# A change to a kernel

A Trainium2 kernel in Tile for eight cores. Each change is traced through the code before it is run; then its result is given, and at the end why.

## The inputs

From the reference program:

~~~python
kernel_name = 'mk_conv_preact_d1_conv_nhwc256_90a124'
_drawn_inputs = setup_float32
def setup_float32(seed: int = 0):
    np.random.seed(seed)
    _w = jnp.asarray
    def _rec_inputs():
        import jax
        import jax.numpy as jnp
        _gk = jax.random.key(0)
        x = -0.0003929 + 0.9999 * jax.random.normal(jax.random.fold_in(_gk, 1), (16, 64, 64, 256), jnp.float32)
        return x
    x = _rec_inputs()
    def _L0_conv_setup():
        import jax, jax.numpy as jnp
        import numpy as np
        B, H, W, C = (16, 64, 64, 256)
        key = jax.random.key(0)
        k1, k2, k3 = jax.random.split(key, 3)
        x = jax.random.normal(k1, (B, H, W, C), dtype=jnp.float32)
        W_qkv = jax.random.normal(k2, (C, 3 * C), dtype=jnp.float32) / np.sqrt(C)
        W_out = jax.random.normal(k3, (C, C), dtype=jnp.float32) / np.sqrt(C)
        b_out = jnp.zeros((C,), dtype=jnp.float32)
        return {'x': x, 'W_qkv': W_qkv, 'W_out': W_out, 'b_out': b_out}
    _L0_conv_all = _L0_conv_setup()
    _L0_conv_in = {k: v for k, v in _L0_conv_all.items() if k in ('W_qkv', 'W_out', 'b_out', )}
    del _L0_conv_all
    return {
        "x": x,
        "L0_conv_W_qkv": _L0_conv_in["W_qkv"],
        "L0_conv_W_out": _L0_conv_in["W_out"],
        "L0_conv_b_out": _L0_conv_in["b_out"],
    }
def setup_float32(seed=0):
    import zlib
    import numpy as np
    out = dict(_drawn_inputs(seed))
    spreads = {'L0_conv_b_out': (0.0, 0.1)}
    factors = {}
    for name, (base, spread) in spreads.items():
        noise = np.random.default_rng([zlib.crc32(name.encode()), seed]).standard_normal(out[name].shape)
        drawn = base * np.exp(spread * noise) if base else spread * noise
        out[name] = jnp.asarray(drawn.astype(out[name].dtype))
    for name, factor in factors.items():
        out[name] = (out[name] * factor).astype(out[name].dtype)
    return out
def setup_inputs():
    return {k: jnp.asarray(v).astype(jnp.bfloat16) for k, v in setup_float32(0).items()}
~~~

## The kernel

This version passes the check below.

~~~python
import re
import ml_dtypes
import numpy as np
from concourse import bass, mybir
from concourse.libnrt import PhysicalAddress, logical_to_physical_core_id
from concourse.replica_groups import get_dma_mask_from_physical
GROUPS = [list(range(8))]
WAVES = [4] * 8
LAND = 6
HALVES = 2
PIECES = tuple((i, i + 1) for i in range(7))
DEPTH = 4
BF = mybir.dt.bfloat16
F32 = mybir.dt.float32
ALU = mybir.AluOpType
ACTF = mybir.ActivationFunctionType
WARM = 15
LO, HI = 1e-20, 1e20
def _order():
    o = []
    text = """d0 warm tr00 tr01 x3 wa x3 sa0 s0 g0 tr10 x2 tr11 x3 d1 h100 bprep0 wb x2 w0 h101 b11 k00 sa1 k01 tr20 s1 g1 t00
        t01 send0 y0 d2 bprep1 w1 tr21 k10 bpreq0 b20 k11 b21 c00 c10 c20 ca0 t10 sa2 s2 g2 c30 t11 fh000 cb0 fh010 fh001
        send1 o000 bprep2 fh011 o001 f01 w2 z000 tr30 o010 k20 o011 z001 bpreq1 tr31 c01 c11 k21 h300 h301 c21 bpreq2 t20 h310 c31
        t21 send2 z010 z011 h311 sa3 ca1 cb1 f10 s3 g3 o10 f11 o11 tr40 bprep3 w3 c02 c12 z10 h400 tr41 h401"""
    last = len(WAVES) - 1
    for i in range(2, last + 1):
        p, n, q, u = i - 1, i + 1, i + 2, i + 3
        text += f" k{n}0" * (n <= last) + f" c0{i}" * (i > 2) + f" h{q}10 h{q}11 sa{q}" * (q <= last) + f" k{n}1" * (n <= last)
        text += f" c1{i}" * (i > 2) + " q" * (i == last) + f" s{q} g{q}" * (q <= last) + f" tr{u}0" * (u <= last)
        text += f" c2{i}" + f" bpreq{n} t{n}0" * (n <= last) + f" c3{i}" + f" t{n}1 send{n}" * (n <= last)
        text += f" h{u}00 h{u}01" * (u <= last) + f" z{p}1 ca{i} cb{i}" + f" bprep{q} w{q}" * (q <= last)
        text += f" f{i}0 o{i}0 f{i}1" + f" tr{u}1" * (u <= last) + f" o{i}1"
        text += f" z{i}0"
    text += f" v z{last}1 end"
    for s in text.split():
        m = re.fullmatch(r"(warm|end|wa|wb|sa|ca|cb|fh|send|bprep|bpreq|tr|c|[ktfodbxwhsgzyqvp])(\d*)", s)
        name, digits = m.groups()
        if name == "c":
            name, digits = "c" + digits[0], digits[1:]
        o.append((name, int(digits)) if name == "x" else (name, *(int(d) for d in digits)))
    return o
ORDER = _order()
def input_shard_spec():
    return {}
def _phys(arm, rank):
    chip0 = arm.logical - arm.logical % 8
    return logical_to_physical_core_id(chip0 + rank, arm.node_id_4, trn_type="TRN2")
def _fallback(tc, xrows, orows, *, ident, gmat, wqkv, wqT, wvo, wqs, bout, ones, ident2):
    nc = tc.nc
    X = mybir.AxisListType.X
    with (
        tc.sbuf_pool(name="fx", bufs=1) as fx,
        tc.sbuf_pool(name="fs", bufs=2) as fs,
        tc.psum_pool(name="fp", bufs=2) as fp,
        tc.psum_pool(name="fT", bufs=1) as fT,
        tc.For_i(0, 16, 1) as b,
    ):
        xt = fx.tile([128, 32, 258], BF, name="fxt")
        xT = fx.tile([128, 2, 4096], BF, name="fxT")
        kT = fx.tile([128, 2, 4096], F32, name="fkT")
        eT = fx.tile([128, 2, 4096], BF, name="feT")
        ex = fx.tile([128, 32, 256], BF, name="fex")
        res = fx.tile([128, 32, 256], BF, name="fres")
        nc.vector.memset(xt[:, :, 255:257], 1.0)
        nc.sync.dma_start(
            out=xt[:, :, 0:256], in_=xrows[bass.ds(b * 4096, 4096), :].rearrange("(p t) c -> p t c", t=32)
        )
        for j in range(32):
            ps = fp.tile([128, 2, 128], BF, name="fa")
            for cc in range(2):
                nc.tensor.transpose(ps[:, cc, :], xt[:, j, cc * 128 : (cc + 1) * 128], ident[:])
            nc.scalar.copy(xT[:, :, j * 128 : (j + 1) * 128], ps[:])
        bs = fs.tile([128, 2, 8, 6], F32, name="fbs")
        st = fs.tile([128, 2, 3], F32, name="fst")
        gst = fs.tile([128, 2, 3], F32, name="fgst")
        a = fs.tile([128, 2], F32, name="fa2")
        for cc in range(2):
            for h in range(8):
                nc.vector.bn_stats(bs[:, cc, h, :], xT[:, cc, h * 512 : (h + 1) * 512])
            nc.vector.bn_aggr(st[:, cc, 0:2], bs[:, cc, :, :].rearrange("p k s -> p (k s)"))
        nc.vector.tensor_tensor(st[:, :, 2], st[:, :, 0], st[:, :, 0], ALU.mult)
        ps = fp.tile([128, 2, 3], F32, name="fb")
        nc.tensor.matmul(
            ps[:].rearrange("p c s -> p (c s)"), lhsT=gmat[:], rhs=st[:].rearrange("p c s -> p (c s)"),
            start=True, stop=True,
        )
        nc.vector.tensor_copy(gst[:], ps[:])
        nc.vector.tensor_tensor(a[:], gst[:, :, 0], gst[:, :, 0], ALU.mult)
        nc.vector.tensor_tensor(a[:], gst[:, :, 2], a[:], ALU.subtract)
        nc.vector.tensor_tensor(a[:], gst[:, :, 1], a[:], ALU.add)
        nc.vector.tensor_scalar(a[:], a[:], 0.0, 1e-5, ALU.max, ALU.add)
        nc.scalar.activation(a[:], a[:], ACTF.Ln)
        nc.scalar.activation(a[:], a[:], ACTF.Exp, scale=-0.5)
        wk = fs.tile([128, 2, 256], BF, name="fwk")
        nm = fs.tile([128, 2], F32, name="fnm")
        mb = fs.tile([128, 2, 2], BF, name="fmb")
        bw = fs.tile([128, 2, 256], F32, name="fbw")
        nc.vector.tensor_scalar(nm[:], gst[:, :, 0], -1.0, None, ALU.mult)
        nc.vector.tensor_copy(mb[:, :, 0], gst[:, :, 0])
        nc.vector.tensor_scalar(mb[:, :, 1], mb[:, :, 0], -1.0, None, ALU.mult)
        for cc in range(2):
            nc.vector.tensor_scalar(wk[:, cc, :], wqkv[:, cc, 256:512], a[:, cc : cc + 1], None, ALU.mult)
            nc.vector.tensor_scalar(bw[:, cc, :], wqs[:], nm[:, cc : cc + 1], a[:, cc : cc + 1], ALU.mult, ALU.mult)
        mx = fs.tile([128, 2, 9], F32, name="fmx")
        for dc in range(2):
            for h in range(8):
                ps = fp.tile([128, 512], F32, name="fb")
                for cc in range(2):
                    nc.tensor.matmul(
                        ps[:], lhsT=wk[:, cc, dc * 128 : (dc + 1) * 128], rhs=xT[:, cc, h * 512 : (h + 1) * 512],
                        start=cc == 0, stop=cc == 1,
                    )
                nc.vector.tensor_copy(kT[:, dc, h * 512 : (h + 1) * 512], ps[:])
                nc.vector.reduce_max(mx[:, dc, h : h + 1], kT[:, dc, h * 512 : (h + 1) * 512], X)
            nc.vector.reduce_max(mx[:, dc, 8:9], mx[:, dc, 0:8], X)
            nc.vector.tensor_scalar(mx[:, dc, 8:9], mx[:, dc, 8:9], -1.0, None, ALU.mult)
            for h in range(8):
                nc.scalar.activation(
                    eT[:, dc, h * 512 : (h + 1) * 512], kT[:, dc, h * 512 : (h + 1) * 512], ACTF.Exp,
                    bias=mx[:, dc, 8:9],
                )
        for j in range(32):
            ps = fp.tile([128, 2, 128], BF, name="fa")
            for dc in range(2):
                nc.tensor.transpose(ps[:, dc, :], eT[:, dc, j * 128 : (j + 1) * 128], ident[:])
            nc.scalar.copy(ex[:, j, :].rearrange("p (d f) -> p d f", d=2), ps[:])
        rc = fs.tile([128, 2], F32, name="frc")
        tn = fs.tile([128, 2, 256], BF, name="ftn")
        for dc in range(2):
            T = fT.tile([128, 257], F32, name=f"fT{dc}")
            for j in range(32):
                nc.tensor.matmul(
                    T[:], lhsT=ex[:, j, dc * 128 : (dc + 1) * 128], rhs=xt[:, j, 0:257], start=j == 0, stop=j == 31
                )
            nc.vector.reciprocal(rc[:, dc : dc + 1], T[:, 256:257])
            nc.vector.tensor_scalar(tn[:, dc, :], T[:, 0:256], rc[:, dc : dc + 1], None, ALU.mult)
        rt = fs.tile([128, 2, 256], BF, name="frt")
        m2 = fs.tile([128, 2, 256], BF, name="fm2")
        bias = fs.tile([128, 256], F32, name="fbias")
        ps = fp.tile([128, 2, 256], F32, name="fb")
        for cc in range(2):
            for dc in range(2):
                nc.tensor.matmul(
                    ps[:, cc, :], lhsT=tn[:, dc, cc * 128 : (cc + 1) * 128], rhs=wqT[:, dc, :],
                    start=dc == 0, stop=dc == 1,
                )
        for cc in range(2):
            nc.vector.scalar_tensor_tensor(rt[:, cc, :], ps[:, cc, :], a[:, cc : cc + 1], bw[:, cc, :], ALU.mult, ALU.add)
        ps = fp.tile([128, 2, 256], F32, name="fb")
        for qc in range(2):
            for cc in range(2):
                nc.tensor.matmul(
                    ps[:, qc, :], lhsT=rt[:, cc, qc * 128 : (qc + 1) * 128], rhs=wvo[:, cc, :],
                    start=cc == 0, stop=cc == 1,
                )
        for qc in range(2):
            nc.vector.scalar_tensor_tensor(
                m2[:, qc, :], ps[:, qc, :], a[:, qc : qc + 1], ident2[:, qc, :], ALU.mult, ALU.add
            )
        ps = fp.tile([128, 256], F32, name="fb")
        nc.tensor.matmul(ps[:], lhsT=ones[0:1, 0:128], rhs=bout[:], start=True, stop=False)
        for i, rhs in ((0, ident2), (1, m2)):
            for qc in range(2):
                nc.tensor.matmul(
                    ps[:], lhsT=mb[:, qc, i : i + 1].to_broadcast([128, 128]), rhs=rhs[:, qc, :],
                    start=False, stop=i == 1 and qc == 1,
                )
        nc.scalar.copy(bias[:], ps[:])
        for j in range(32):
            ps = fp.tile([128, 256], F32, name="fb")
            for cc in range(2):
                nc.tensor.matmul(
                    ps[:], lhsT=xT[:, cc, j * 128 : (j + 1) * 128], rhs=m2[:, cc, :], start=cc == 0, stop=cc == 1
                )
            nc.vector.tensor_tensor(res[:, j, :], ps[:], bias[:], ALU.add)
        nc.sync.dma_start(
            out=orows[bass.ds(b * 4096, 4096), :].rearrange("(p t) c -> p t c", t=32), in_=res[:]
        )
def kernel(tc, ins, outs):
    nc = tc.nc
    x = ins["x"]
    out = outs[0]
    xrows = x.rearrange("b h w c -> (b h w) c")
    orows = out.rearrange("b h w c -> (b h w) c")
    pid = nc.sync.partition_id()
    gs = sorted({g for g in WAVES})
    ident_np = np.eye(128, dtype=np.float32).astype(ml_dtypes.bfloat16)
    g_np = np.kron(np.eye(16), np.ones((8, 8)) / 8.0).astype(np.float32)
    sel_np = np.zeros((8, 48, 4 * len(gs)), np.float32)
    for gi, g in enumerate(gs):
        for p in range(8):
            for r in range(8):
                if r // g == p // g:
                    for s in range(6):
                        sel_np[p, r * 6 + s, gi * 4 + s // 3 * 2 + min(s % 3, 1)] = 1.0 / g
    ident_d = nc.inline_tensor(ident_np, name="ident_c")
    g_d = nc.inline_tensor(g_np, name="gmat_c")
    sel_d = nc.inline_tensor(sel_np.reshape(8 * 48, 4 * len(gs)), name="sel_c")
    waves = []
    b0 = 0
    for g in WAVES:
        waves.append((g, b0, 4096 // g, 8 // g))
        b0 += 8 // g
    assert b0 == 16
    wave_first = []
    n = 0
    for g, b, n_w, nch in waves:
        wave_first.append(n)
        n += nch
    nw = len(waves)
    E = mybir.EngineType
    with tc.sbuf_pool(name="const", bufs=1) as cp:
        ident = cp.tile([128, 128], BF, name="ident")
        gmat = cp.tile([128, 128], F32, name="gmat")
        wqkv = cp.tile([128, 2, 768], BF, name="wqkv")
        wout = cp.tile([128, 2, 256], BF, name="wout")
        sel = cp.tile([48, 4 * len(gs)], F32, name="sel")
        bout = cp.tile([1, 256], BF, name="bout")
        ones = cp.tile([128, 512], BF, name="ones")
        ident2 = cp.tile([128, 2, 256], BF, name="ident2")
        wqT = cp.tile([128, 2, 256], BF, name="wqT")
        wvT = cp.tile([128, 2, 256], BF, name="wvT")
        wvo = cp.tile([128, 2, 256], BF, name="wvo")
        wqs = cp.tile([128, 256], F32, name="wqs")
        flag = cp.tile([1, 1], mybir.dt.int32, name="flag")
        with (
            tc.sbuf_pool(name="big", bufs=1) as bp,
            tc.sbuf_pool(name="xp", bufs=16) as xp,
            tc.sbuf_pool(name="xq", bufs=7) as xq,
            tc.sbuf_pool(name="wp", bufs=2) as wp,
            tc.sbuf_pool(name="ep", bufs=2) as ep,
            tc.sbuf_pool(name="op", bufs=4) as op,
            tc.psum_pool(name="pt", bufs=2) as pt,
            tc.psum_pool(name="pm", bufs=2) as pm,
            tc.psum_pool(name="pT", bufs=1) as pT,
        ):
            stl = [bp.tile([48, 128], F32, name=f"stl{w}") for w in range(nw)]
            tls = [
                bp.tile([128, g - 1, 2, 257], BF, name=f"tl{w}") if g > 1 else None
                for w, (g, b, n_w, nch) in enumerate(waves)
            ]
            lands = [bp.tile([128, 7, 1024], BF, name=f"land{i}") for i in range(LAND)]
            rland = bp.tile([128, 16], F32, name="rland")
            rall = bp.tile([128, 16], F32, name="rall")
            nc.gpsimd.memset(rland[:], 1.0)
            shared = [t[:] for t in (rland, *stl, *(t for t in tls if t is not None), *lands)]
            scratch = nc.dram_tensor("gate_scratch", [nw, 2], BF)
            xn, xT = [], []
            def load_chunk(w, k):
                g, b, n_w, nch = waves[w]
                t = xp.tile([128, 4, 258], BF, name="xn")
                nc.gpsimd.memset(t[:, :, 255:257], 1.0)
                src = xrows[bass.ds(pid * n_w + (b * 4096 + k * 512), 512), :]
                nc.sync.dma_start(out=t[:, :, 0:256], in_=src.rearrange("(p t) c -> p t c", t=4))
                xn.append(t)
            def load(i):
                if i == 0:
                    nc.scalar.dma_start(out=ident[:], in_=ident_d[:, :])
                    nc.scalar.dma_start(out=gmat[:], in_=g_d[:, :])
                    load_chunk(0, 0)
                    load_chunk(0, 1)
                    nc.sync.dma_start(out=wqkv[:], in_=ins["L0_conv_W_qkv"].rearrange("(c p) d -> p c d", p=128))
                    nc.sync.dma_start(out=sel[:], in_=sel_d[bass.ds(pid * 48, 48), :])
                    nc.sync.dma_start(out=wout[:], in_=ins["L0_conv_W_out"].rearrange("(c p) d -> p c d", p=128))
                    load_chunk(1, 0)
                    load_chunk(1, 1)
                    load_chunk(2, 0)
                    load_chunk(2, 1)
                    nc.sync.dma_start(out=bout[:], in_=ins["L0_conv_b_out"].rearrange("(o c) -> o c", o=1))
                    nc.gpsimd.memset(ident2[:], 0.0)
                    for c in range(2):
                        nc.gpsimd.tensor_copy(ident2[:, c, c * 128 : (c + 1) * 128], ident[:])
                else:
                    rest = [(w, k) for w in (range(3, 4) if i == 1 else range(4, nw)) for k in range(waves[w][3])]
                    for w, k in rest:
                        load_chunk(w, k)
            curT = []
            st_w = {}
            def new_T(first=False):
                T = [pT.tile([128, 512], F32, name=f"T{i}") for i in range(2)]
                if not first:
                    curT[:] = T
                    return T
                nc.tensor.matmul(
                    T[0][:, 257:512], lhsT=ones[:, 0:128], rhs=ones[:, 0:255], start=True, stop=True, skip_group_check=True
                )
                curT[:] = T
                return T
            def fill(n):
                for i in range(n):
                    nc.tensor.matmul(
                        curT[0][:, 257:512], lhsT=ones[:, 0:128], rhs=ones[:, 0:255], start=False, stop=True,
                        skip_group_check=True,
                    )
            def warm():
                nc.vector.memset(ones[:], 1.0)
                st_w[0] = {"T": new_T(True)}
                fill(WARM)
            def weights():
                for off, dst in ((0, wqT), (512, wvT)):
                    ps = pt.tile([128, 2, 256], BF, name="ptx")
                    for dc in range(2):
                        for cc in range(2):
                            nc.tensor.transpose(
                                ps[:, dc, cc * 128 : (cc + 1) * 128],
                                wqkv[:, cc, off + dc * 128 : off + (dc + 1) * 128],
                                ident[:],
                            )
                    nc.scalar.copy(dst[:], ps[:])
            def weights_b():
                ps = pt.tile([128, 2, 256], F32, name="ptx")
                for cc in range(2):
                    for ec in range(2):
                        nc.tensor.matmul(
                            ps[:, cc, :], lhsT=wvT[:, ec, cc * 128 : (cc + 1) * 128], rhs=wout[:, ec, :],
                            start=ec == 0, stop=ec == 1,
                        )
                nc.scalar.copy(wvo[:], ps[:])
                ps = pt.tile([128, 2, 256], F32, name="ptx")
                for dc in range(2):
                    nc.tensor.matmul(ps[:, 0, :], lhsT=ones[:, 0:128], rhs=wqT[:, dc, :], start=dc == 0, stop=dc == 1)
                nc.scalar.copy(wqs[:], ps[:, 0, :])
            bss = {}
            def tr(w, k):
                g, b, n_w, nch = waves[w]
                if k == 0:
                    bss[w] = wp.tile([128, 2, nch, 6], F32, name="bs")
                t = xn[wave_first[w] + k]
                tt = xq.tile([128, 2, 512], BF, name="xT")
                xT.append(tt)
                if w == 0:
                    for cc in range(2):
                        ps = pm.tile([128, 512], BF, name="mm") if k else pt.tile([128, 512], BF, name="ptx")
                        for j in range(4):
                            nc.tensor.transpose(
                                ps[:, j * 128 : (j + 1) * 128], t[:, j, cc * 128 : (cc + 1) * 128], ident[:]
                            )
                        nc.vector.bn_stats(bss[w][:, cc, k, :], ps[:])
                        nc.scalar.copy(tt[:, cc, :], ps[:])
                    return
                ps = pt.tile([128, 2, 512], BF, name="ptx")
                for j in range(4):
                    for cc in range(2):
                        nc.tensor.transpose(
                            ps[:, cc, j * 128 : (j + 1) * 128], t[:, j, cc * 128 : (cc + 1) * 128], ident[:]
                        )
                nc.scalar.copy(tt[:], ps[:])
            def bn_half(w, k, cc):
                nc.vector.bn_stats(bss[w][:, cc, k, :], xT[wave_first[w] + k][:, cc, :])
            def bn(w, k):
                tt = xT[wave_first[w] + k]
                for cc in range(2):
                    nc.vector.bn_stats(bss[w][:, cc, k, :], tt[:, cc, :])
            st_ps, st_x = {}, {}
            def stat_aggr(w):
                st = wp.tile([128, 2, 3], F32, name="st")
                for cc in range(2):
                    nc.vector.bn_aggr(st[:, cc, 0:2], bss[w][:, cc, :, :].rearrange("p k s -> p (k s)"))
                nc.vector.tensor_tensor(st[:, :, 2], st[:, :, 0], st[:, :, 0], ALU.mult)
                st_ps[w] = st
            def stat(w):
                st = st_ps[w]
                ps = curT[1][0:6, 260:388] if w not in (0, 2) else pm.tile([6, 128], F32, name="mm")
                nc.tensor.matmul(
                    ps[:], lhsT=st[:].rearrange("p c s -> p (c s)"), rhs=gmat[:], start=True, stop=True, skip_group_check=True
                )
                st_ps[w] = ps
            def stat_send(w):
                ps = st_ps[w]
                stx = wp.tile([6, 128], F32, name="stx")
                st_x[w] = stx
                nc.vector.tensor_copy(stx[:], ps[:])
                inc = cc_.remote_dma_broadcast_einops(
                    stl[w][:], stx[:], remote_sem=sem_st[w], repeat="R p f -> S (R p) f"
                )
                cc_.wait_inc(sem_st[w], inc, acquire=[stl[w][:]])
            def bprep(w):
                gi = gs.index(waves[w][0])
                ps = curT[1][:, 400:404].rearrange("p (c s) -> p c s", c=2) if w else pm.tile([128, 2, 2], F32, name="mm")
                nc.tensor.matmul(
                    ps[:].rearrange("p c s -> p (c s)"), lhsT=stl[w][:], rhs=sel[:, gi * 4 : gi * 4 + 4],
                    start=True, stop=True, skip_group_check=True,
                )
                gst = wp.tile([128, 2, 2], F32, name="gst")
                a = wp.tile([128, 2], F32, name="a")
                nc.vector.tensor_copy(gst[:], ps[:])
                nc.vector.tensor_tensor(a[:], gst[:, :, 0], gst[:, :, 0], ALU.mult)
                nc.vector.tensor_tensor(a[:], ps[:, :, 1], a[:], ALU.subtract)
                nc.vector.tensor_scalar(a[:], a[:], 0.0, 1e-5, ALU.max, ALU.add)
                nc.scalar.activation(a[:], a[:], ACTF.Ln)
                nc.scalar.activation(a[:], a[:], ACTF.Exp, scale=-0.5)
                st_w.setdefault(w, {}).update(gst=gst, a=a)
            def wscale(w):
                a = st_w[w]["a"]
                wk = wp.tile([128, 2, 256], BF, name="wk")
                for cc in range(2):
                    if w > 1:
                        nc.scalar.activation(wk[:, cc, :], wqkv[:, cc, 256:512], ACTF.Copy, scale=a[:, cc : cc + 1])
                    else:
                        nc.vector.tensor_scalar(wk[:, cc, :], wqkv[:, cc, 256:512], a[:, cc : cc + 1], None, ALU.mult)
                st_w[w]["wk"] = wk
            def bprep2(w):
                d = st_w[w]
                mb = wp.tile([128, 2, 2], BF, name="mb")
                bw = wp.tile([128, 2, 256], F32, name="bw")
                nm = wp.tile([128, 2], F32, name="nm")
                for cc in range(2):
                    nc.scalar.activation(nm[:, cc : cc + 1], d["gst"][:, cc, 0:1], ACTF.Copy, scale=d["a"][:, cc : cc + 1])
                nc.scalar.copy(mb[:, 0, :], d["gst"][:, :, 0])
                nc.scalar.activation(mb[:, 1, :], mb[:, 0, :], ACTF.Copy, scale=-1.0)
                for cc in range(2):
                    nc.scalar.activation(bw[:, cc, :], wqs[:], ACTF.Copy, scale=nm[:, cc : cc + 1])
                d.update(mb=mb, bw=bw)
            es = {}
            def kmm(w, k):
                tt, wk = xT[wave_first[w] + k], st_w[w]["wk"]
                kp = pm.tile([128, 4, 256], F32, name="mm")
                for j in range(4):
                    for cc in range(2):
                        nc.tensor.matmul(
                            kp[:, j, :], lhsT=tt[:, cc, j * 128 : (j + 1) * 128], rhs=wk[:, cc, :],
                            start=cc == 0, stop=cc == 1,
                        )
                e = ep.tile([128, 4, 256], BF, name="e")
                nc.scalar.activation(e[:], kp[:], ACTF.Exp)
                es[w, k] = e
            def tmm(w, k):
                nch = waves[w][3]
                if k == 0:
                    if w:
                        st_w[w]["T"] = new_T()
                T, e, t = st_w[w]["T"], es[w, k], xn[wave_first[w] + k]
                for j in range(4):
                    for dc in range(2):
                        nc.tensor.matmul(
                            T[dc][:, 0:257], lhsT=e[:, j, dc * 128 : (dc + 1) * 128], rhs=t[:, j, 0:257],
                            start=k == 0 and j == 0, stop=k == nch - 1 and j == 3,
                            skip_group_check=True,
                        )
            def done_T(w):
                cc_.wait_inc(
                    sem_lt[w], 16, acquire_for_writing=[st_w[w]["tx"][:]], block_collective=True
                )
            def tsend(w):
                g = waves[w][0]
                T, tl = st_w[w]["T"], tls[w]
                if g == 1:
                    return
                tx = wp.tile([128, 2, 257], BF, name="tx")
                nc.vector.tensor_copy(tx[:, 0, :], T[0][:, 0:257])
                nc.scalar.copy(tx[:, 1, :], T[1][:, 0:257])
                for arm in tc.SwitchCoreId([E.Pool], n=256):
                    r = arm.logical % 8
                    base = r - r % g
                    dsts, mask = [], 0xFFFF
                    for d in range(1, g):
                        ph = _phys(arm, base + ((r - base) ^ d))
                        pa = PhysicalAddress.from_phys(ph, node_id=arm.node_id_4)
                        mask &= get_dma_mask_from_physical(arm.pa.phys, ph)
                        dsts.append(bass.Dst(tl[:, d - 1, :, :], rid=pa.rid, pnc=pa.pnc, write_sem=sem_t[w].sem))
                    assert mask == 0xFFFF
                    cc_.remote_dma_fused(
                        [bass.RemoteDMATransfer(dma_engine_mask=mask, src=tx[:], dsts=dsts)], local_sem=sem_lt[w]
                    )
                    if w:
                        done_T(w - 1)
                cc_.wait_inc(sem_t[w], 16 * (g - 1), acquire=[tl[:]])
                st_w[w]["tx"] = tx
            def c0(w):
                d, tl = st_w[w], tls[w]
                dsum = wp.tile([128, 2, 1], F32, name="dsum")
                nc.vector.reduce_sum(
                    dsum[:, :, 0], tl[:, :, :, 256:257].rearrange("p i d o -> p d (i o)"), mybir.AxisListType.X
                )
                nc.vector.tensor_tensor(dsum[:], dsum[:], d["tx"][:, :, 256:257], ALU.add)
                nc.vector.reciprocal(rall[:, 2 * w : 2 * w + 2], dsum[:, :, 0])
            def c1(w):
                g = waves[w][0]
                d = st_w[w]
                tl = tls[w]
                rc = rall[:, 2 * w : 2 * w + 2]
                tn = wp.tile([128, 2, 256], BF, name="tn")
                d["tn"] = tn
                T = pt.tile([128, 2, 256], F32, name="ptx")
                for dc in range(2):
                    for i in range(g):
                        nc.tensor.matmul(
                            T[:, dc, :], lhsT=ident[:], rhs=d["tx"][:, dc, 0:256] if i == 0 else tl[:, i - 1, dc, 0:256],
                            start=i == 0, stop=i == g - 1,
                        )
                for dc in range(2):
                    nc.vector.tensor_scalar(tn[:, dc, :], T[:, dc, :], rc[:, dc : dc + 1], None, ALU.mult)
            def c2(w):
                d = st_w[w]
                ps = pt.tile([128, 2, 256], F32, name="ptx")
                rt = wp.tile([128, 2, 256], BF, name="rt")
                for cc in range(2):
                    for dc in range(2):
                        nc.tensor.matmul(
                            ps[:, cc, :], lhsT=d["tn"][:, dc, cc * 128 : (cc + 1) * 128], rhs=wqT[:, dc, :],
                            start=dc == 0, stop=dc == 1,
                        )
                for cc in range(2):
                    nc.vector.scalar_tensor_tensor(
                        rt[:, cc, :], ps[:, cc, :], d["a"][:, cc : cc + 1], d["bw"][:, cc, :], ALU.mult, ALU.subtract
                    )
                d["rt"] = rt
            def c3(w):
                d = st_w[w]
                ps = pt.tile([128, 2, 256], F32, name="ptx")
                for qc in range(2):
                    for cc in range(2):
                        nc.tensor.matmul(
                            ps[:, qc, :], lhsT=d["rt"][:, cc, qc * 128 : (qc + 1) * 128], rhs=wvo[:, cc, :],
                            start=cc == 0, stop=cc == 1,
                        )
                m2 = wp.tile([128, 2, 256], BF, name="m2")
                for qc in range(2):
                    nc.vector.scalar_tensor_tensor(
                        m2[:, qc, :], ps[:, qc, :], d["a"][:, qc : qc + 1], ident2[:, qc, :], ALU.mult, ALU.add
                    )
                d["m2"] = m2
            def c4a(w):
                d = st_w[w]
                mb = d["mb"]
                ps = pt.tile([128, 256], F32, name="ptx")
                nc.tensor.matmul(ps[:], lhsT=ones[0:1, 0:128], rhs=bout[:], start=True, stop=False)
                for qc in range(2):
                    nc.tensor.matmul(ps[:], lhsT=mb[:, 0, qc : qc + 1].to_broadcast([128, 128]), rhs=ident2[:, qc, :], start=False, stop=False)
                d["bp"] = ps
            def c4b(w):
                d = st_w[w]
                mb, m2, ps = d["mb"], d["m2"], d["bp"]
                for qc in range(2):
                    nc.tensor.matmul(ps[:], lhsT=mb[:, 1, qc : qc + 1].to_broadcast([128, 128]), rhs=m2[:, qc, :], start=False, stop=qc == 1)
                bias = wp.tile([128, 1, 256], F32, name="bias")
                nc.scalar.copy(bias[:, 0, :], ps[:])
                d["bias"] = bias
            def rsend():
                for arm in tc.SwitchCoreId([E.Pool], n=256):
                    r = arm.logical % 8
                    if r == 0:
                        cc_.wait_entry_barrier(synchronizes=[rland[:]])
                        cc_.wait_inc(sem_r, 8, acquire=[rland[:]])
                    elif r == 4:
                        root = _phys(arm, 0)
                        mask = get_dma_mask_from_physical(arm.pa.phys, root)
                        if mask == 0xFFFF:
                            mask = 0xAAAA
                        pa = PhysicalAddress.from_phys(root, node_id=arm.node_id_4)
                        cc_.remote_dma(
                            rland[:], rall[:], remote_sem=sem_r, pid=pa.pnc, routing_id=pa.rid, dma_engine_mask=mask,
                            local_sem=sem_lr,
                        )
            def verify():
                ok = bp.tile([128, 2, 16], F32, name="ok")
                oks = bp.tile([128, 1], F32, name="oks")
                onef = bp.tile([128, 1], F32, name="onef")
                nc.vector.memset(onef[:], 1.0)
                for i, t in enumerate((rall, rland)):
                    nc.vector.tensor_scalar(ok[:, i, :], t[:], HI, None, ALU.is_le)
                    nc.vector.scalar_tensor_tensor(ok[:, i, :], t[:], LO, ok[:, i, :], ALU.is_ge, ALU.mult)
                nc.vector.reduce_sum(oks[:], ok[:].rearrange("p i w -> p (i w)"), mybir.AxisListType.X)
                ps = pt.tile([1, 1], F32, name="ptx")
                nc.tensor.matmul(ps[:], lhsT=oks[:], rhs=onef[:], start=True, stop=True)
                nc.vector.tensor_scalar(flag[:], ps[:], 4095.5, None, ALU.is_lt)
                st_w["flag"] = nc.values_load(flag[0:1, 0:1], min_val=0, max_val=1)
            fps = {}
            mines = []
            def parts(i):
                return 2 if i < HALVES else 1
            def done_o(i):
                cc_.wait_inc(sem_lo[i], 8 * parts(i), acquire_for_writing=[mines[i][:]], block_collective=True)
            def end():
                for arm in tc.SwitchCoreId([E.Pool], n=256):
                    done_T(nw - 1)
                    if arm.logical % 8 == 4:
                        cc_.wait_inc(sem_lr, 8, acquire_for_writing=[rall[:]], block_collective=True)
                    if arm.logical % 8:
                        done_o(14)
                        done_o(15)
            def fin(w, k):
                g, b, n_w, nch = waves[w]
                d = st_w[w]
                tt = xT[wave_first[w] + k]
                fp = pm.tile([128, 4, 256], F32, name="mm")
                for j in range(4):
                    for cc in range(2):
                        nc.tensor.matmul(
                            fp[:, j, :], lhsT=tt[:, cc, j * 128 : (j + 1) * 128], rhs=d["m2"][:, cc, :],
                            start=cc == 0, stop=cc == 1,
                        )
                fps[w, k] = fp
            def fin_half(w, cc, h):
                tt = xT[wave_first[w]]
                if cc == 0:
                    fps[w, 0, h] = pm.tile([128, 2, 256], F32, name="mm")
                for j in (2 * h, 2 * h + 1):
                    nc.tensor.matmul(
                        fps[w, 0, h][:, j % 2, :], lhsT=tt[:, cc, j * 128 : (j + 1) * 128], rhs=st_w[w]["m2"][:, cc, :],
                        start=cc == 0 and j % 2 == 0, stop=cc == 1, skip_group_check=True,
                    )
            def out_chunk(w, k, h=0):
                i = wave_first[w] + k
                nh = parts(i)
                if h == 0:
                    mines.append(op.tile([128, 1024], BF, name="mine"))
                mine, land = mines[i], lands[i % LAND]
                fp = fps[w, k, h][:] if (w, k, h) in fps else fps[w, k][:, h * 4 // nh : (h + 1) * 4 // nh, :]
                n = 1024 // nh
                cols = slice(h * n, (h + 1) * n)
                nc.vector.tensor_tensor(
                    mine[:, cols].rearrange("p (t c) -> p t c", c=256), fp,
                    st_w[w]["bias"][:].to_broadcast([128, 4 // nh, 256]), ALU.add,
                )
                s = sem_o[i] if h == 0 else sem_p[i]
                if i >= LAND:
                    up = cc_.remote_sem_update_broadcast(sem_f[i - LAND], release=[land[:]])
                    cc_.wait_inc(
                        sem_f[i - LAND], up.ins.remote_sem_inc(), acquire_for_writing=[land[:]], block_collective=True
                    )
                for arm in tc.SwitchCoreId([E.Pool], n=256):
                    r = arm.logical % 8
                    if r == 0:
                        cc_.wait_entry_barrier(synchronizes=[land[:, :, cols]])
                        cc_.wait_inc(s, 7 * 8, acquire=[land[:, :, cols]])
                        continue
                    root = _phys(arm, 0)
                    mask = get_dma_mask_from_physical(arm.pa.phys, root)
                    if mask == 0xFFFF:
                        mask = 0x5555 if r % 2 else 0xAAAA
                    pa = PhysicalAddress.from_phys(root, node_id=arm.node_id_4)
                    cc_.remote_dma(
                        land[:, r - 1, cols], mine[:, cols], remote_sem=s, pid=pa.pnc, routing_id=pa.rid,
                        dma_engine_mask=mask, local_sem=sem_lo[i],
                    )
                    if i >= 2:
                        done_o(i - 2)
                if h == nh - 1:
                    with tc.If(pid == 0):
                        paced(
                            nc.sync.dma_start(
                                out=region(w, k)[:, 0:1, :], in_=mine[:].rearrange("p (o f) -> p o f", o=1)
                            )
                        )
            def region(w, k):
                g, b, n_w, nch = waves[w]
                return orows[b * 4096 : b * 4096 + 8 * n_w, :].rearrange(
                    "(r k p t) c -> k p r (t c)", r=8, k=nch, p=128, t=4
                )[k]
            def gate(w):
                nc.sync.dma_start(out=scratch[w : w + 1, :], in_=st_w[w]["tx"][0:1, 0, 0:2])
            stores = []
            def paced(store):
                if len(stores) >= DEPTH:
                    tc.add_manual_dep(
                        store.ins, stores[-DEPTH],
                        mybir.DependencyInfo(mybir.DependencyClass.Sync, mybir.DependencyReason.DATA),
                        reason="bounded store queue",
                    )
                stores.append(store.ins.name)
            def store_land(w, k, h=0):
                i = wave_first[w] + k
                n = 1024 // parts(i)
                cols = slice(h * n, (h + 1) * n)
                with tc.If(pid == 0):
                    for p0, p1 in PIECES[:: parts(i)]:
                        p1 = min(p0 + parts(i), 7)
                        paced(
                            nc.sync.dma_start(
                                out=region(w, k)[:, p0 + 1 : p1 + 1, cols], in_=lands[i % LAND][:, p0:p1, cols]
                            )
                        )
            nc.scalar.preload_act_table_set("natural_log_exp_and_others")
            n_f = 16 - LAND
            with (
                tc.collective(replica_groups=GROUPS, shared_outs=shared, sems=3 * nw + 34 + n_f + 7) as cc_,
                tc.manual_schedule(engines={E.PE, E.DVE, E.Activation, E.Pool, E.SP}),
            ):
                sem_st = cc_.sems[0:nw]
                sem_t = cc_.sems[nw : 2 * nw]
                sem_o = cc_.sems[2 * nw : 2 * nw + 16]
                sem_f = cc_.sems[2 * nw + 16 : 2 * nw + 16 + n_f]
                sem_lo = cc_.sems[2 * nw + 16 + n_f : 2 * nw + 32 + n_f]
                sem_lt = cc_.sems[2 * nw + 32 + n_f : 3 * nw + 32 + n_f]
                sem_r, sem_lr, *sem_p = cc_.sems[3 * nw + 32 + n_f :]
                for name, *args in ORDER:
                    {"d": load, "warm": warm, "tr": tr, "b": bn, "x": fill, "w": wscale, "sa": stat_aggr, "s": stat, "g": stat_send, "wa": weights, "wb": weights_b, "h": bn_half, "bprep": bprep, "bpreq": bprep2,
                     "k": kmm, "t": tmm, "send": tsend, "c0": c0, "c1": c1, "c2": c2, "c3": c3, "ca": c4a, "cb": c4b, "fh": fin_half, "f": fin,
                     "o": out_chunk, "z": store_land, "y": gate, "end": end, "q": rsend, "v": verify}[name](*args)
        with tc.If(st_w["flag"] != 0):
            _fallback(
                tc, xrows, orows, ident=ident, gmat=gmat, wqkv=wqkv, wqT=wqT, wvo=wvo, wqs=wqs, bout=bout, ones=ones,
                ident2=ident2,
            )
~~~

## The check

Each version is built for the chip and then run in the instruction-level simulator with its race detector on. The run must end, and the outputs must be finite and agree with the reference within bounds. A version can fail by a data race, a semaphore race, a deadlock, NaN or inf, wrong values, a read of memory that it has not written, or a refusal by the build. The simulator fills memory that was never written with NaN and refuses most reads of bytes that still belong to an earlier tile. Tile gives a tile its slot at its first write; tiles of one tag take their slots in the order in which the code first writes them, while other ready work may be reordered; a deadlock over slots is found when the kernel is built. The race detector takes semaphore waits and drains, with what follows from them, as order. Queue order serves between TensorE's matmuls and transposes, except in the row-tile case below; on another engine it does not order a compute instruction's write after an earlier compute instruction's read, whatever the distance. It also counts as data races, when nothing orders them, two engines on one PSUM bank and 32-partition quadrant, reads included; two matmuls from different row tiles of one tiling mode into one bank and quadrant; and two Pool instructions in which different Q7 cores both read or both write the same 16 partitions, the cores being counted from each operand's start partition. A wait on an engine's compute instruction covers its earlier compute instructions. Most reads of SBUF or PSUM bytes last written under another tensor's name are refused, padding included.

## Change 1, to the kernel above

~~~diff
--- before.py
+++ after.py
@@ -7,7 +7,7 @@
 GROUPS = [list(range(8))]
 WAVES = [4] * 8
 LAND = 6
-HALVES = 2
+HALVES = 4
 PIECES = tuple((i, i + 1) for i in range(7))
 DEPTH = 4
 BF = mybir.dt.bfloat16
@@ -37,7 +37,13 @@
         name, digits = m.groups()
         if name == "c":
             name, digits = "c" + digits[0], digits[1:]
-        o.append((name, int(digits)) if name == "x" else (name, *(int(d) for d in digits)))
+        args = tuple(int(d) for d in digits)
+        if name == "x":
+            args = (int(digits),)
+        if name in ("o", "z") and len(args) == 2 and 2 * args[0] + args[1] < HALVES:
+            o += [(name, *args, 0), (name, *args, 1)]
+        else:
+            o.append((name, *args))
     return o
 ORDER = _order()
 def input_shard_spec():
@@ -634,7 +640,7 @@
                         land[:, r - 1, cols], mine[:, cols], remote_sem=s, pid=pa.pnc, routing_id=pa.rid,
                         dma_engine_mask=mask, local_sem=sem_lo[i],
                     )
-                    if i >= 2:
+                    if i >= 2 and h == 0:
                         done_o(i - 2)
                 if h == nh - 1:
                     with tc.If(pid == 0):
~~~

### Trace

1. The diff, hunk by hunk.
 - `HALVES = 4`: `parts(i)` becomes 2 for i = 2, 3 (wave 1). This touches `out_chunk`, `store_land` and `done_o`, hence `mines[2..3]`, `lands[2..3]`, `sem_o`, `sem_p` and `sem_lo`.
 - `_order`: two-digit `o`/`z` tokens with 2w+k < 4 are emitted twice, h = 0 and 1.
 - `out_chunk`: `done_o(i - 2)` runs only at h == 0.

2. Parser by hand. `x3` gives ("x", 3) and `warm` gives ("warm",), as before. `c00` is renamed to "c0" with digits "0" before `args` is formed, so ("c0", 0). `o000` has three digits, so `len(args) == 2` leaves it alone; `z010` likewise. `o10`: 2·1+0 = 2 < 4, giving (o,1,0,0) and (o,1,0,1). `o11`: 3 < 4, doubled. `z10` stands in the text; `z11` comes from `z{p}1` at i = 2. Both are doubled. `o20` gives 4, which stays single, as does every later one. Each of chunks 0..3 therefore has exactly two `o` and two `z` calls.

3. Does each half find its PSUM source? For (1,0,0), `(w, k, h) in fps` is false, because only (0,0,0) and (0,0,1) have three parts. The source is `fps[1, 0][:, h*4//2 : (h+1)*4//2, :]`: 0:2, then 2:4. Shape [128,2,256] matches the bias broadcast `4 // nh` = 2 and the 512 columns of `mine` at c=256. `f10` precedes both calls and `f11` precedes both `o11` calls. Bank traffic: the PE writes each half of `f10` before DVE reads that half, through a tracked dependency on the same tile. The next `mm` tiles are `f11` and `k30`; `k30` takes `f10`'s slot only after the second DVE read, which waits on nothing later.

4. Semaphore indices. nw = 8 and n_f = 10: the total is 24+34+10+7 = 75, and the tail starts at 24+32+10 = 66, leaving 9. Two go to `sem_r, sem_lr`, so `sem_p` has 7 entries. `sem_p[2]` and `sem_p[3]` exist and have no other user. Remote counts: h = 0 sends to `sem_o[2]`, h = 1 to `sem_p[2]`, each from seven senders with 8 engines, meeting `wait_inc(s, 7 * 8, ...)` = 56. One wait cannot be met by the other half's increments.

5. Local counts: can a wait be short or repeated? Chunk 2's two sends add 8+8 to `sem_lo[2]`; chunk 4 runs `done_o(2)`, waiting for `8 * parts(i)` = 16. Chunk 3 likewise gives 16, awaited in chunk 5. Backward: chunk 2 at h = 0 runs `done_o(0)` for the 16 of chunk 0, whose halves `o000` and `o001` are earlier on Pool. At h = 1, `h == 0` skips it; a second wait there would have had no increments. Chunk 3 consumes `sem_lo[1]` once, in the same way. Chunks 4 to 15 have h = 0, so chunk 15 runs `done_o(13)` and `end` takes 14 and 15. Every `sem_lo` is consumed once, and no wait sits between the two sends of one chunk, so the 16 asks for both complete.

6. `mine` slots. `if h == 0: mines.append(...)` makes one tile per chunk, so `mines[i]` keeps its index. With 4 buffers chunks 0..3 are fresh. Chunk 6 takes chunk 2's slot after `done_o(2)` in chunk 4, and on the root after the store at `h == nh - 1`. DVE writes columns 512:1024 of `mine` while the first half may still be leaving from 0:512: the bytes are disjoint by `cols`.

7. Landing and stores. `store_land(1,0,h)` steps `PIECES[::2]`: p0 = 0, 2, 4, 6 with p1 = 2, 4, 6, 7. Destinations are ranks 1:3, 3:5, 5:7, 7:8, so all seven are covered, and rank 0 comes from `mine`. The shapes are [128,2,512], last [128,1,512], on both sides, within 1024 columns. The halves cover rows t 0-1 and 2-3, so no DRAM overlap arises. The root acquires `land[:, :, cols]` per half before the matching store.

8. Reuse of `lands[2]`: chunk 8 (`o40`) releases `land[:]` by `sem_f[2]`. `z100` and `z101` come earlier in the order, and the root's release covers the whole tile, so both halves' stores are tracked. `z11` at loop i = 2 also precedes chunk 9's `o41`. Chunks 2 and 3 are below `LAND`, so no free wait is duplicated.

9. Does pacing close a cycle on SP? Wave 1 adds one store per chunk (8 land stores in place of 7). `stores[-DEPTH]` always names an earlier SP store, and the Pool acquires those stores need come earlier in the order. The edges only point backward.

10. Weighing. No fault was met. The riskiest new access is reuse of `mines[2]` after two sends on one `sem_lo[2]`; `cc_.wait_inc(sem_lo[i], 8 * parts(i), ...)`, run once through `h == 0`, closes it. A pass is the forecast.

Verdict before the run: it passes the check (chance of passing: 92 in 100).

### Result

The version passed the check.

## Why change 1 passed

A near version deadlocked:

~~~text
concourse.bass_interp.DeadlockException: Deadlock detected!
 Core 3 deadlocked waiting for Sem177 (DVE_88), sem=102 is_ge 208 in instruction I-15102
 Core 3 deadlocked waiting for Sem143 (collective_42_88), sem=16 is_ge 32 in instruction I-20326
~~~

From that version to this one:

~~~diff
--- before.py
+++ after.py
@@ -641,5 +641,5 @@
                         dma_engine_mask=mask, local_sem=sem_lo[i],
                     )
-                    if i >= 2:
+                    if i >= 2 and h == 0:
                         done_o(i - 2)
                 if h == nh - 1:
~~~

The fragile place is the local send count of a halved chunk. Each non-root core sends each of chunks 0 to 3 twice, each send adding 8 to `sem_lo[i]`, so 16 is all that ever arrives. `done_o` announces `8 * parts(i)`, which is 16 for these chunks, so it may run only once per chunk.

`if i >= 2 and h == 0:` ensures that for chunks 0 and 1, whose waits stand in halved chunks (those for chunks 2 and 3 stand in the unhalved chunks 4 and 5): chunk 2 calls `done_o(0)` once and chunk 3 calls `done_o(1)` once, although `out_chunk` now runs twice for each.

The near version had `if i >= 2:`. There the second half announces another 16 on the same semaphore, making 32, with no sends to supply it. Its message shows this: a collective semaphore on core 3, `sem=16 is_ge 32`. That semaphore is `sem_lo[0]`: the second `done_o(0)`, in chunk 2's second half, comes before any wait on `sem_lo[1]` and holds Pool there. The 42 in the message agrees, as `sem_lo` begins at slot 16 + 16 + 10 = 42. `done_o` uses `block_collective=True`, so the wait runs on Pool and holds the later sends. The DVE count stuck at 102 of 208 is likely work held up behind it.

The landing side holds as well: the halves use `sem_o[i]` and `sem_p[i]`, each receiving 7 × 8 = 56 for its own wait.

On a chip. No chip run of this version is shown, and a pass in the simulator leaves that open.

The trace in hindsight. The forecast was right. Step 5 decided it: it counted 16 sent and one wait of 16 per chunk, and named the missing increments a second wait would meet; the near version's 16 against 32 confirms it. Step 5 is false in "no wait sits between the two sends of one chunk": in chunks 2 and 3 the `done_o(i - 2)` at h = 0 stands between them, and it is harmless because it waits on an earlier chunk's semaphore, whose sends are all issued. Step 10 credits `h == 0` for the single wait on `sem_lo[2]`, but that wait stands in chunk 4, which is not halved and runs once in any case; the guard matters for `sem_lo[0]` and `sem_lo[1]`. Step 9's "8 land stores in place of 7" holds per chunk: `PIECES[::2]` gives four stores per half, eight per halved chunk against seven, so wave 1 adds two land stores over its two chunks. The rest recounts: 75 semaphores, `sem_p` of 7 entries, 56 per half. The pass settles for the simulator the doubts over `lands` reuse and the pacing edges.

To carry over. When a transfer is split so that its function runs more than once per item, recount every wait in that function: a wait for an earlier item's full send count must run once per item, or it announces increments that no send supplies.
